# First version of a fused four-layer adapter chain in raw Bass: folded weights, split float32r matmuls, hand-placed SBUF overlays and semaphores across all five engines

A Trainium2 kernel in raw Bass, reviewed for correctness before it was run.

## The reference

~~~python
import numpy as np
import jax
import jax.numpy as jnp
def _softmax(x, axis=-1):
    return jax.nn.softmax(x, axis=axis)
def _gelu(x):
    return jax.nn.gelu(x, approximate=True)
def _silu(x):
    return jax.nn.silu(x)
def _sigmoid(x):
    return jax.nn.sigmoid(x)
def _layernorm(x, axis=-1, eps=1e-05):
    m = jnp.mean(x, axis=axis, keepdims=True)
    v = jnp.var(x, axis=axis, keepdims=True)
    return (x - m) / jnp.sqrt(v + eps)
def _scatter_add(tgt, idx, src, axis=0):
    return tgt.at[idx].add(src)
def _segment_sum(src, seg, n):
    return jax.ops.segment_sum(src, seg, n)
kernel_name = 'mk_cond_resid_d4_seqx_r8_1dbbbb'
def setup_inputs(seed: int=0):
    np.random.seed(seed)
    _w = jnp.asarray
    def _rec_inputs():
        import jax
        import jax.numpy as jnp
        _rk = jax.random.key(seed)
        x = -0.000125 + 0.9999 * jax.random.normal(jax.random.fold_in(_rk, 1), (8, 128, 512), jnp.float32)
        _lenS = 128 - jax.random.randint(jax.random.fold_in(_rk, 7), (8,), 0, max(1, 128 // 4) + 1, jnp.int32)
        _lenS2 = 128 - jax.random.randint(jax.random.fold_in(_rk, 8), (8,), 0, max(1, 128 // 4) + 1, jnp.int32)
        condB_codebook = -0.0625 + 0.715345 * jax.random.normal(jax.random.fold_in(_rk, 11), (8,), jnp.float32)
        itok_B_3_7 = jax.random.randint(jax.random.fold_in(_rk, 12), (8,), 3, 8, jnp.int32)
        itok_B_0_2 = jax.random.randint(jax.random.fold_in(_rk, 13), (8,), 0, 3, jnp.int32)
        itok_B_0_7 = jax.random.randint(jax.random.fold_in(_rk, 14), (8,), 0, 8, jnp.int32)
        return (x, condB_codebook, itok_B_3_7, itok_B_0_2, itok_B_0_7)
    x, condB_codebook, itok_B_3_7, itok_B_0_2, itok_B_0_7 = _rec_inputs()
    def _L0_cond_setup():
        import jax, jax.numpy as jnp
        import numpy as np
        GROUP = 128
        LORA_ALPHA = 32.0
        LORA_RANK = 64
        key = jax.random.key(seed)
        k1, k2, k3, k4 = jax.random.split(key, 4)
        O, I = (512, 512)
        x = jax.random.normal(k1, (4, 256, I), dtype=jnp.float32)
        weight = jax.random.normal(k2, (O, I), dtype=jnp.float32) * 0.02
        wg = weight.reshape(O, I // GROUP, GROUP)
        scale_log = jnp.log(jnp.clip(jnp.max(jnp.abs(wg), axis=2, keepdims=True), 1e-05))
        codebook = jnp.array([-1.0, -0.25, 0.0, 1.0], dtype=jnp.float32)
        lora_A = jax.random.normal(k3, (LORA_RANK, I), dtype=jnp.float32) * 0.02
        lora_B = jax.random.normal(k4, (O, LORA_RANK), dtype=jnp.float32) * 0.02
        return {'x': x, 'weight': weight, 'scale_log': scale_log, 'codebook': codebook, 'lora_A': lora_A, 'lora_B': lora_B}
    _L0_cond_all = _L0_cond_setup()
    _L0_cond_in = {k: v for k, v in _L0_cond_all.items() if k in ('weight', 'scale_log', 'lora_A', 'lora_B')}
    del _L0_cond_all
    def _L1_cond_setup():
        import jax, jax.numpy as jnp
        import numpy as np
        RANK = 16
        ALPHA = 16.0
        SCALING = ALPHA / RANK
        N_ADAPTERS = 8
        IN_F = 512
        OUT_F = 512
        BATCH = 4
        SEQ = 256
        key = jax.random.key(seed)
        kx, ka, kb, ki = jax.random.split(key, 4)
        x = jax.random.normal(kx, (BATCH, SEQ, IN_F), dtype=jnp.float32)
        A = jax.random.normal(ka, (N_ADAPTERS, OUT_F, RANK), dtype=jnp.float32) * 0.02
        B = jax.random.normal(kb, (N_ADAPTERS, RANK, IN_F), dtype=jnp.float32) * 0.02
        adapter_ids = jax.random.randint(ki, (BATCH,), 0, N_ADAPTERS, dtype=jnp.int32)
        return {'x': x, 'A': A, 'B': B, 'adapter_ids': adapter_ids}
    _L1_cond_all = _L1_cond_setup()
    _L1_cond_in = {k: v for k, v in _L1_cond_all.items() if k in ('A', 'B')}
    del _L1_cond_all
    def _L2_cond_setup():
        import jax, jax.numpy as jnp
        import numpy as np
        B, S, D_IN, D_OUT = (4, 256, 512, 512)
        R, NUM_LABELERS = (32, 5)
        LORA_SCALING = 16 / 32
        key = jax.random.key(seed)
        k1, k2, k3, k4, k5 = jax.random.split(key, 5)
        x = jax.random.normal(k1, (B, S, D_IN), dtype=jnp.float32)
        labeler_index = jax.random.randint(k2, (B,), 0, NUM_LABELERS, dtype=jnp.int64)
        W = jax.random.normal(k3, (D_OUT, D_IN), dtype=jnp.float32) * 0.02
        lora_A = jax.random.normal(k4, (NUM_LABELERS, D_IN, R), dtype=jnp.float32) * 0.02
        lora_B_w = jax.random.normal(k5, (D_OUT, R), dtype=jnp.float32) * 0.02
        return {'x': x, 'labeler_index': labeler_index, 'W': W, 'lora_A': lora_A, 'lora_B_w': lora_B_w}
    _L2_cond_all = _L2_cond_setup()
    _L2_cond_in = {k: v for k, v in _L2_cond_all.items() if k in ('W', 'lora_A', 'lora_B_w')}
    del _L2_cond_all
    def _L3_cond_setup():
        import jax, jax.numpy as jnp
        import numpy as np
        TOP_K = 2
        LANG_BIAS = 5.0
        SCALING = 32.0 / 16.0
        LANGUAGE_PAD_ID = -1
        key = jax.random.key(seed)
        ks = jax.random.split(key, 6)
        B, T, D, O, E, R = (4, 256, 512, 512, 8, 16)
        x = jax.random.normal(ks[0], (B, T, D), dtype=jnp.float32)
        language_ids = jax.random.randint(ks[1], (B,), 0, E).astype(jnp.int64)
        W = jax.random.normal(ks[2], (O, D), dtype=jnp.float32) * (1.0 / np.sqrt(D))
        Wr = jax.random.normal(ks[3], (E, D), dtype=jnp.float32) * (1.0 / np.sqrt(D))
        A = jax.random.normal(ks[4], (E, R, D), dtype=jnp.float32) * (1.0 / np.sqrt(D))
        Bm = jax.random.normal(ks[5], (O, R), dtype=jnp.float32) * 0.0
        Bm = jnp.broadcast_to(Bm, (E, O, R)) + jax.random.normal(ks[5], (E, O, R), dtype=jnp.float32) * 0.02
        return {'x': x, 'language_ids': language_ids, 'W': W, 'Wr': Wr, 'A': A, 'B': Bm}
    _L3_cond_all = _L3_cond_setup()
    _L3_cond_in = {k: v for k, v in _L3_cond_all.items() if k in ('W', 'Wr', 'A', 'B')}
    del _L3_cond_all
    return {'x': x, 'condB_codebook': condB_codebook, 'itok_B_3_7': itok_B_3_7, 'itok_B_0_2': itok_B_0_2, 'itok_B_0_7': itok_B_0_7, 'L0_cond_weight': _L0_cond_in['weight'], 'L0_cond_scale_log': _L0_cond_in['scale_log'], 'L0_cond_lora_A': _L0_cond_in['lora_A'], 'L0_cond_lora_B': _L0_cond_in['lora_B'], 'L1_cond_A': _L1_cond_in['A'], 'L1_cond_B': _L1_cond_in['B'], 'L2_cond_W': _L2_cond_in['W'], 'L2_cond_lora_A': _L2_cond_in['lora_A'], 'L2_cond_lora_B_w': _L2_cond_in['lora_B_w'], 'L3_cond_W': _L3_cond_in['W'], 'L3_cond_Wr': _L3_cond_in['Wr'], 'L3_cond_A': _L3_cond_in['A'], 'L3_cond_B': _L3_cond_in['B']}
def reference(x, condB_codebook, itok_B_3_7, itok_B_0_2, itok_B_0_7, L0_cond_weight, L0_cond_scale_log, L0_cond_lora_A, L0_cond_lora_B, L1_cond_A, L1_cond_B, L2_cond_W, L2_cond_lora_A, L2_cond_lora_B_w, L3_cond_W, L3_cond_Wr, L3_cond_A, L3_cond_B):
    import jax
    import jax.numpy as jnp
    def _L0_cond_ref(x, weight, scale_log, codebook, lora_A, lora_B):
        import jax, jax.numpy as jnp
        import numpy as np
        GROUP = 128
        LORA_ALPHA = 32.0
        LORA_RANK = 64
        O, I = weight.shape
        lora_delta = lora_B @ lora_A * (LORA_ALPHA / LORA_RANK)
        cb = codebook / jnp.clip(jnp.max(jnp.abs(codebook)), 1e-08)
        scale = jnp.exp(scale_log)
        wg = (weight + lora_delta).reshape(O, I // GROUP, GROUP)
        normalized = wg / scale
        thresholds = (cb[:-1] + cb[1:]) * 0.5
        idx = jnp.searchsorted(thresholds, normalized, side='left')
        quantized = cb[idx]
        w = jax.lax.stop_gradient(quantized - normalized) + normalized
        w_q = (w * scale).reshape(O, I)
        w_eff = w_q + lora_delta
        return x @ w_eff.T
    def _L1_cond_ref(x, A, B, adapter_ids):
        import jax, jax.numpy as jnp
        import numpy as np
        RANK = 16
        ALPHA = 16.0
        SCALING = ALPHA / RANK
        N_ADAPTERS = 8
        IN_F = 512
        OUT_F = 512
        BATCH = 4
        SEQ = 256
        B_sel = B[adapter_ids]
        A_sel = A[adapter_ids]
        Bx = jnp.einsum('bni,bri->bnr', x, B_sel)
        out = jnp.einsum('bnr,bor->bno', Bx, A_sel)
        return out * SCALING
    def _L2_cond_ref(x, labeler_index, W, lora_A, lora_B_w):
        import jax, jax.numpy as jnp
        import numpy as np
        B, S, D_IN, D_OUT = (4, 256, 512, 512)
        R, NUM_LABELERS = (32, 5)
        LORA_SCALING = 16 / 32
        base = jnp.einsum('bsi,oi->bso', x, W)
        labelers_A = lora_A[labeler_index]
        low = jnp.einsum('bsi,bir->bsr', x, labelers_A)
        delta = jnp.einsum('bsr,or->bso', low, lora_B_w) * LORA_SCALING
        return base + delta
    def _L3_cond_ref(x, language_ids, W, Wr, A, B):
        import jax, jax.numpy as jnp
        import numpy as np
        TOP_K = 2
        LANG_BIAS = 5.0
        SCALING = 32.0 / 16.0
        LANGUAGE_PAD_ID = -1
        base = jnp.einsum('btd,od->bto', x, W)
        E = Wr.shape[0]
        logits = jnp.einsum('btd,ed->bte', x.astype(jnp.float32), Wr.astype(jnp.float32))
        expert_targets = language_ids
        valid = expert_targets >= 0
        tgt = jnp.where(valid, expert_targets, 0)
        bias = jax.nn.one_hot(tgt, E, dtype=logits.dtype) * LANG_BIAS
        bias = jnp.where(valid[:, None], bias, 0.0)
        logits = logits + bias[:, None, :]
        topw, topi = jax.lax.top_k(logits, TOP_K)
        weights = jax.nn.softmax(topw, axis=-1)
        gates = jnp.sum(jax.nn.one_hot(topi, E, dtype=weights.dtype) * weights[..., None], axis=-2)
        gates = gates.astype(x.dtype)
        h = jnp.einsum('btd,erd->bter', x, A)
        lora_out = jnp.einsum('bter,bte,eor->bto', h, gates, B)
        return base + SCALING * lora_out
    x = x + _L0_cond_ref(x, L0_cond_weight, L0_cond_scale_log, condB_codebook, L0_cond_lora_A, L0_cond_lora_B)
    x = x + _L1_cond_ref(x, L1_cond_A, L1_cond_B, itok_B_3_7)
    x = x + _L2_cond_ref(x, itok_B_0_2, L2_cond_W, L2_cond_lora_A, L2_cond_lora_B_w)
    x = x + _L3_cond_ref(x, itok_B_0_7, L3_cond_W, L3_cond_Wr, L3_cond_A, L3_cond_B)
    return x
_drawn_inputs = setup_inputs
def setup_inputs(seed=0):
    import zlib
    import numpy as np
    out = dict(_drawn_inputs(seed))
    spreads = {}
    factors = {'L2_cond_lora_A': 2.829, 'L2_cond_lora_B_w': 2.823, 'L3_cond_Wr': 3.993}
    for name, (base, spread) in spreads.items():
        noise = np.random.default_rng([zlib.crc32(name.encode()), seed]).standard_normal(out[name].shape)
        drawn = base * np.exp(spread * noise) if base else spread * noise
        out[name] = jnp.asarray(drawn.astype(out[name].dtype))
    for name, factor in factors.items():
        out[name] = (out[name] * factor).astype(out[name].dtype)
    return out
~~~

## The kernel

A first version; none has passed the check yet.

The kernel folds four residual layers into combined matrices: (I+W3)ᵀ with router and expert columns, then times (I+W2)ᵀ, then times the quantised first layer, so each batch row needs one main product plus small rank corrections. Every matmul operand is split into high and low float32r halves and, outside `add_v`, multiplied in three passes to stay near fp32. ScalarE makes high halves, VectorE and GpSimd make low halves, and PSUM banks rotate through a fixed list of uses. The codebook quantiser is a nested threshold sum shared by VectorE and ScalarE, with unrelated split work slotted between its steps.

~~~python
from contextlib import ExitStack
import concourse.bass as bass
from concourse import mybir
F32 = mybir.dt.float32
F32R = mybir.dt.float32r
I32 = mybir.dt.int32
U32 = mybir.dt.uint32
ALU = mybir.AluOpType
ACT = mybir.ActivationFunctionType
AX = mybir.AxisListType
P = 128
HI, LO = 0, 1
PASSES = ((HI, HI), (HI, LO), (LO, HI))
def layer_chain(nc, x, codebook, adapter_id, labeler_id, language_id, W0, scale_log, LA0, LB0, A1, B1, W2, L2, R2,
                W3, Wr, A3, B3, out):
    NB, T, D = x.shape
    KT = D // P
    G = KT
    RL0 = LA0.shape[0]
    RA = A1.shape[2]
    RB = L2.shape[2]
    E, RE = A3.shape[0], A3.shape[1]
    NC = E + E * RE
    V = RB + RA
    QW = D + NC
    RW = QW + NB * V
    RP = RW // 3
    XW = QW + D
    NCB = codebook.shape[0]
    assert (T, D, NC, V, RB * KT, NCB, E) == (P, 512, 136, 48, P, 8, 8) and RW % 3 == 0
    LORA0_SCALE, L2_SCALE, L3_SCALE, LANG_BIAS = 0.5, 0.5, 2.0, 5.0
    LO_ROW = 64
    VW = LO_ROW + V
    NS, NOUT = 3, 3
    ctx = ExitStack()
    with ctx:
        at = [(nc.sbuf_base + 63) // 64 * 64]
        def put(name, shape, dt, offset):
            return nc.alloc_sbuf_tensor_at(name, shape, dt, offset=offset)
        def sb(name, shape, dt=F32):
            n = 4
            for s in shape[1:]:
                n *= s
            offset = at[0]
            at[0] += (n + 63) // 64 * 64
            assert at[0] <= nc.sbuf_top, (name, at[0], nc.sbuf_top)
            return put(name, shape, dt, offset), offset
        w0, w0_at = sb("w0", [P, KT, D])
        w2, w2_at = sb("w2", [P, KT, D])
        w3, w3_at = sb("w3", [P, KT, D])
        x_a, xa_at = sb("x_first_half", [P, NB // 2, D])
        x_b = put("x_second_half", [P, NB // 2, D], F32, w3_at)
        early_at = at[0]
        lb, _ = sb("lb", [P, KT, RL0])
        la, _ = sb("la", [RL0, D])
        la_s, _ = sb("la_split", [RL0, 2, D], F32R)
        lbt_s, _ = sb("lbt_split", [RL0, 2, D], F32R)
        a3, _ = sb("a3", [P, D])
        b1, _ = sb("b1", [P, D])
        l2, _ = sb("l2", [P, KT, NB, RB])
        early_end = at[0]
        l2_s = put("l2_split", [P, 2, KT, NB * RB], F32R, early_at)
        r2_x = put("r2_scaled", [P, KT, KT, RB], F32, early_at + 2 * KT * NB * RB * 4)
        wr, _ = sb("wr", [E, D])
        a1, _ = sb("a1", [P, KT, NB, RA])
        r2, _ = sb("r2", [P, KT, RB])
        b3, _ = sb("b3", [P, KT, E, RE])
        xt, _ = sb("xt_split", [P, 2, NB, KT, T], F32R)
        w0_s, _ = sb("w0_split", [P, 2, KT, D], F32R)
        pc, _ = sb("p3c_w2_then_r", [P, 2, KT, XW], F32R)
        qc, _ = sb("qc_split", [P, 2, KT, RW], F32R)
        a1_s, _ = sb("a1_split", [P, 2, KT, P], F32R)
        r2_s, _ = sb("r2_split", [P, 2, KT, P], F32R)
        b3t = put("b3t_split", [P, 2, D], F32R, w3_at)
        al_raw = put("al_raw", [P, 2, 2, P], F32, w3_at + 2 * D * 4)
        al_s = put("al_split", [P, 2, 2, P], F32R, w3_at + 3 * D * 4)
        t1 = put("t1_split", [P, 2, QW], F32R, w2_at)
        t2 = put("t2_split", [P, 2, QW], F32R, xa_at)
        s_hi = put("s_hi", [VW, NS, QW], F32R, early_at)
        s_lo = put("s_lo", [V, NS, QW], F32R, early_at + NS * QW * 4)
        assert early_end - early_at >= 2 * NS * QW * 4, (early_end - early_at)
        outs = put("out_rows", [P, NOUT, D], F32, w0_at)
        ld, _ = sb("ld", [P, KT, D])
        nrm, _ = sb("normalized", [P, 2, KT, P])
        acc, acc_at = sb("level_sum", [P, 2, KT, P])
        bia, _ = sb("level_biased", [P, 2, KT, P])
        ident, _ = sb("ident", [P, P])
        diag, _ = sb("diag", [P, 2, NB, RA])
        iota_i, _ = sb("iota_i", [P, E], I32)
        iota, _ = sb("iota", [P, E])
        ids_a, _ = sb("ids_adapter", [1, NB], I32)
        ids_l, _ = sb("ids_labeler", [1, NB], I32)
        lang_i, _ = sb("lang_i", [P, NB], I32)
        lang, _ = sb("lang", [P, NB])
        lbias, _ = sb("lang_bias", [P, NB, E])
        cb, _ = sb("cb", [P, NCB])
        cbn, _ = sb("cbn", [P, NCB])
        thr, _ = sb("thr", [P, NCB])
        step, _ = sb("step", [P, NCB])
        tiny, _ = sb("tiny", [P, 4])
        slog, _ = sb("slog", [P, KT, G])
        scale, _ = sb("scale", [P, KT, G])
        rscale, _ = sb("rscale", [P, KT, G])
        vn = put("v_rows", [P, 2, P], F32R, acc_at)
        vt = put("v_cols", [P, 2, T], F32R, acc_at + 2 * P * 4)
        lg, _ = sb("logits", [P, E])
        top, _ = sb("top", [P, 8])
        top_i, _ = sb("top_i", [P, 8], U32)
        top_f, _ = sb("top_f", [P, 8])
        gw, _ = sb("gate_weights", [P, 8])
        gate, _ = sb("gate", [P, 3, E])
        hg = put("h_gated", [P, 2, E * RE], F32, acc_at + 4 * P * 4)
        hgt = put("hgt_split", [P, 2, T], F32R, acc_at + 6 * P * 4)
        ps = ctx.enter_context(nc.psum_tensor("ps", [P, 8, 512], F32))
        def sem(name):
            return ctx.enter_context(nc.semaphore(name))
        ld_ids, ld_lang, ld_cb, ld_scale, ld_lb, ld_la, ld_w3, ld_w2 = (
            sem(f"loaded_{n}") for n in ("ids", "lang", "cb", "scale", "lb", "la", "w3", "w2"))
        ld_w0 = [sem(f"loaded_w0_{i}") for i in range(2)]
        ld_wr, ld_a3, ld_b3, ld_r2, ld_b1, ld_l2, ld_a1 = (
            sem(f"loaded_{n}") for n in ("wr", "a3", "b3", "r2", "b1", "l2", "a1"))
        ld_x = [sem(f"loaded_x_{i}") for i in range(2)]
        s_loaded = [sem(f"s_loaded_{i}") for i in range(NS)]
        stored = [sem(f"stored_{i}") for i in range(NOUT)]
        made = sem("constants_made")
        s_zeroed = sem("s_rows_zeroed")
        eye3, eye2 = sem("w3_plus_identity"), sem("w2_plus_identity")
        eye_ld = sem("ld_plus_identity")
        w2_hi, w2_lo = sem("w2_hi"), sem("w2_lo")
        la_hi, la_lo = sem("la_hi"), sem("la_lo")
        a1_hi, a1_lo = sem("a1_hi"), sem("a1_lo")
        l2_hi, l2_lo = sem("l2_hi"), sem("l2_lo")
        l2_laid = sem("l2_laid_out")
        r2_hi, r2_lo = sem("r2_hi"), sem("r2_lo")
        al_masked = sem("al_masked")
        filled, high, low = sem("bank_filled"), sem("bank_high"), sem("bank_low")
        exped, dve_chain = sem("scale_exp"), sem("dve_chain")
        q_n, q_sum, q_bias, q_err, q_fin = (sem(f"quant_{n}") for n in ("normal", "sum", "bias", "err", "fin"))
        w0_hi, w0_lo = sem("w0_hi"), sem("w0_lo")
        small_done, v_hi, v_lo, vt_up, vt_copied, z_done = (
            sem(n) for n in ("small_done", "v_hi", "v_lo", "v_turned", "v_copied", "z_done"))
        gap_ready, exp_done, hg_ready, hgt_up, hgt_hi, hgt_lo, main_done, out_copied = (
            sem(n) for n in ("gap_ready", "exp_done", "hg_ready", "hg_turned", "hgt_hi", "hgt_lo", "main_done",
                             "out_copied"))
        USES = (["lbt", "c0", "c1"] + [f"ld{i}" for i in range(KT)] + [f"p3_{i}" for i in range(KT)]
                + [f"qc{i}{h}" for i in range(KT) for h in "ab"] + [f"x{b}" for b in range(NB)]
                + ["b1t", "b3t", "al", "t2a", "t2b", "t1a", "t1b"]
                + [f"r{g}{c}" for g in range(G) for c in range(3)])
        AT = {n: i for i, n in enumerate(USES)}
        def bank(name):
            return ps[:, AT[name] % 8]
        def place(name):
            u = ps[:, AT[name] % 8]
            if name == "lbt":
                return u[0:RL0, :], lbt_s[:, :, :], LORA0_SCALE
            if name[0] == "c":
                j = 2 * int(name[1])
                return (u[:, 0:2 * NC].rearrange("p (k n) -> p k n", k=2), pc[:, :, j:j + 2, D:QW], 1.0)
            if name.startswith("p3"):
                return u, pc[:, :, int(name[3]), 0:D], 1.0
            if name.startswith("qc"):
                i = int(name[2])
                return (u, qc[:, :, i, 0:D], 1.0) if name[3] == "a" else (u[:, 0:NC], qc[:, :, i, D:QW], 1.0)
            if name[0] == "x":
                return u.rearrange("p (k t) -> p k t", k=KT), xt[:, :, int(name[1])], 1.0
            if name == "b1t":
                dst = qc[:, :, :, QW:RW].rearrange("p s k (b v) -> p s k b v", v=V)[:, :, :, :, RB:V]
                return u.rearrange("p (k b r) -> p k b r", k=KT, b=NB), dst, 1.0
            if name == "b3t":
                return u, b3t[:, :, :], L3_SCALE
            if name[0] == "t":
                t = t1 if name[1] == "1" else t2
                return (u, t[:, :, 0:D], 1.0) if name[2] == "a" else (u[:, 0:NC], t[:, :, D:QW], 1.0)
            if name[0] == "r":
                c = int(name[2])
                return u[:, 0:RP], pc[:, :, int(name[1]), c * RP:(c + 1) * RP], 1.0
            raise KeyError(name)
        MAIN, SMALL, VT_BANK, HGT_BANK = [0, 1, 6], [2, 7], 5, 4
        l2_cols = qc[:, :, :, QW:RW].rearrange("p s k (b v) -> p s k b v", v=V)[:, :, :, :, 0:RB]
        block = ctx.enter_context(nc.Block())
        @block.sync
        def _(sp):
            def rows(w):
                return w.rearrange("(k p) n -> p k n", p=P)
            sp.dma_start(ids_a[:], adapter_id.rearrange("(a n) -> a n", a=1)).then_inc(ld_ids, 16)
            sp.dma_start(ids_l[:], labeler_id.rearrange("(a n) -> a n", a=1)).then_inc(ld_ids, 16)
            sp.dma_start(lb[:], rows(LB0)).then_inc(ld_lb, 16)
            sp.dma_start(la[:], LA0).then_inc(ld_la, 16)
            sp.dma_start(cb[:], codebook.partition_broadcast(P)).then_inc(ld_cb, 16)
            sp.dma_start(slog[:], scale_log.rearrange("(k p) g a -> p k (g a)", p=P)).then_inc(ld_scale, 16)
            for i in range(2):
                sp.dma_start(w0[:, 2 * i:2 * i + 2], rows(W0)[:, 2 * i:2 * i + 2]).then_inc(ld_w0[i], 16)
            sp.dma_start(wr[:], Wr).then_inc(ld_wr, 16)
            sp.dma_start(a3[:], A3.rearrange("e r d -> (e r) d")).then_inc(ld_a3, 16)
            sp.dma_start(w3[:], rows(W3)).then_inc(ld_w3, 16)
            sp.dma_start(w2[:], rows(W2)).then_inc(ld_w2, 16)
            sp.dma_start(x_a[:], x[0:NB // 2].rearrange("b t d -> t b d")).then_inc(ld_x[0], 16)
            sp.wait_ge(ld_ids, 32)
            chosen = [sp.value_load(ids_a[0:1, b:b + 1], min_val=0, max_val=A1.shape[0] - 1) for b in range(NB)]
            for b in range(NB):
                sp.dma_start(b1[b * RA:(b + 1) * RA, :],
                             B1[bass.ds(chosen[b], 1)].rearrange("e r d -> (e r) d")).then_inc(ld_b1, 16)
            for b in range(NB):
                which = sp.value_load(ids_l[0:1, b:b + 1], min_val=0, max_val=L2.shape[0] - 1)
                sp.dma_start(l2[:, :, b, :], L2[bass.ds(which, 1)].rearrange("e (k p) r -> p (e k) r", p=P))\
                  .then_inc(ld_l2, 16)
            sp.wait_ge(filled, AT[f"p3_{KT - 1}"] + 1)
            sp.dma_start(x_b[:], x[NB // 2:NB].rearrange("b t d -> t b d")).then_inc(ld_x[1], 16)
            for b in range(NB):
                sp.dma_start(a1[:, :, b, :],
                             A1[bass.ds(chosen[b], 1)].rearrange("e (k p) r -> p (e k) r", p=P))\
                  .then_inc(ld_a1, 16)
            sp.dma_start(r2[:], rows(R2)).then_inc(ld_r2, 16)
            for k in range(KT):
                sp.dma_start(b3[:, k], B3.rearrange("e (k p) r -> k p e r", p=P)[k]).then_inc(ld_b3, 16)
            sp.dma_start(lang_i[:], language_id.partition_broadcast(P)).then_inc(ld_lang, 16)
            sp.wait_ge(low, AT["t2b"] + 1)
            sp.wait_ge(s_zeroed, 1)
            for s in range(NS):
                for dst, half in ((s_hi[0:RB, s], HI), (s_hi[LO_ROW:LO_ROW + RB, s], HI), (s_lo[0:RB, s], LO)):
                    sp.dma_start(dst.bitcast(F32), t2[0:RB, half].bitcast(F32)).then_inc(s_loaded[s], 16)
            sp.wait_ge(low, AT["t1b"] + 1)
            for b in range(NB + NOUT):
                if b < NB:
                    if b >= NS:
                        sp.wait_ge(z_done, b - NS + 1)
                    s = b % NS
                    for dst, half in ((s_hi[RB:V, s], HI), (s_hi[LO_ROW + RB:VW, s], HI), (s_lo[RB:V, s], LO)):
                        sp.dma_start(dst.bitcast(F32), t1[b * RA:(b + 1) * RA, half].bitcast(F32)).then_inc(s_loaded[s], 16)
                o = b - NOUT
                if o >= 0:
                    sp.wait_ge(out_copied, o + 1)
                    sp.dma_start(out[o], outs[:, o % NOUT]).then_inc(stored[o % NOUT], 16)
            for s in range(NOUT):
                sp.wait_ge(stored[s], 16 * len(range(s, NB, NOUT)))
        @block.gpsimd
        def _(pool):
            pool.memset(ident[:], 0.0).then_inc(made, 1)
            pool.memset(diag[:], 1.0).then_inc(made, 1)
            pool.iota(iota_i[:], [[1, E]], base=0, channel_multiplier=0).then_inc(made, 1)
            pool.wait_ge(made, 2)
            pool.affine_select(out=ident[:], in_=ident[:], compare_op=ALU.not_equal, fill=1.0, base=0,
                               pattern=[[-1, P]], channel_multiplier=1).then_inc(made, 1)
            pool.affine_select(out=diag[:], in_=diag[:], compare_op=ALU.is_ge, fill=0.0, base=RB - 1,
                               pattern=[[-P, 2], [RB, NB], [0, RA]], channel_multiplier=-1).then_inc(made, 1)
            pool.wait_ge(made, 5)
            pool.affine_select(out=diag[:], in_=diag[:], compare_op=ALU.is_ge, fill=0.0, base=0,
                               pattern=[[P, 2], [-RB, NB], [0, RA]], channel_multiplier=1).then_inc(made, 1)
            pool.wait_ge(ld_w3, 16)
            for k in range(KT):
                pool.tensor_tensor(w3[:, k, k * P:(k + 1) * P], w3[:, k, k * P:(k + 1) * P], ident[:], ALU.add)\
                    .then_inc(eye3, 1)
            pool.wait_ge(ld_w2, 16)
            for k in range(KT):
                pool.tensor_tensor(w2[:, k, k * P:(k + 1) * P], w2[:, k, k * P:(k + 1) * P], ident[:], ALU.add)\
                    .then_inc(eye2, 1)
            for k in range(KT):
                pool.wait_ge(w2_hi, k + 1)
                pool.tensor_tensor(pc[:, LO, k, QW:XW], w2[:, k], pc[:, HI, k, QW:XW].bitcast(F32), ALU.subtract)\
                    .then_inc(w2_lo, 1)
            for k in range(KT):
                pool.wait_ge(high, AT[f"ld{k}"] + 1)
                pool.tensor_tensor(ld[:, k, k * P:(k + 1) * P], ld[:, k, k * P:(k + 1) * P], ident[:], ALU.add)\
                    .then_inc(eye_ld, 1)
            def finish(g):
                cols = w0[:, :, g * P:(g + 1) * P]
                pool.wait_ge(q_err, g + 1)
                pool.tensor_tensor(cols, cols, nrm[:, g % 2], ALU.add).then_inc(q_fin, 1)
                pool.wait_ge(q_fin, 3 * g + 1)
                pool.tensor_tensor(cols, cols, scale[:, :, g:g + 1].to_broadcast([P, KT, P]), ALU.mult)\
                    .then_inc(q_fin, 1)
                pool.wait_ge(q_fin, 3 * g + 2)
                if g == 0:
                    pool.wait_ge(eye_ld, KT)
                pool.tensor_tensor(cols, cols, ld[:, :, g * P:(g + 1) * P], ALU.add).then_inc(q_fin, 1)
            finish(0)
            finish(1)
            pool.wait_ge(l2_hi, 1)
            pool.tensor_tensor(l2_s[:, LO], l2[:].rearrange("p k b r -> p k (b r)"), l2_s[:, HI].bitcast(F32),
                               ALU.subtract).then_inc(l2_lo, 1)
            pool.wait_ge(a1_hi, 1)
            pool.tensor_tensor(a1_s[:, LO].rearrange("p k n -> p (k n)"),
                               a1[:].rearrange("p k b r -> p (k b r)"),
                               a1_s[:, HI].rearrange("p k n -> p (k n)").bitcast(F32), ALU.subtract)\
                .then_inc(a1_lo, 1)
            finish(2)
            finish(3)
            pool.wait_ge(low, AT["al"] + 1)
            for half in (HI, LO):
                pool.tensor_tensor(al_s[:, half], al_raw[:, half], diag[:].rearrange("p h b r -> p h (b r)"), ALU.mult)\
                    .then_inc(al_masked, 1)
            pool.wait_ge(filled, AT["al"] + 1)
            pool.memset(s_hi[RB:LO_ROW].bitcast(F32), 0.0).then_inc(s_zeroed, 1)
        @block.scalar
        def _(act):
            def hi_of(name):
                act.wait_ge(filled, AT[name] + 1)
                if name[:2] == "ld":
                    act.activation(ld[:, int(name[2])], bank(name), ACT.Copy).then_inc(high, 1)
                elif name == "al":
                    act.activation(al_s[:, HI], bank(name)[:, 0:2 * P].rearrange("p (h n) -> p h n", h=2), ACT.Copy)\
                        .then_inc(high, 1)
                else:
                    src, dst, by = place(name)
                    act.activation(dst[:, HI], src, ACT.Copy, scale=by).then_inc(high, 1)
            def add_step(pair, s):
                for par in range(2):
                    act.wait_ge(q_sum, 14 * pair + 2 * s + par + 1)
                    act.activation(bia[:, par], acc[:, par], ACT.Identity, bias=step[:, 5 - s:6 - s])\
                        .then_inc(q_bias, 1)
            def w0_high(g):
                act.wait_ge(q_fin, 3 * g + 3)
                act.activation(w0_s[:, HI, :, g * P:(g + 1) * P], w0[:, :, g * P:(g + 1) * P], ACT.Copy)\
                    .then_inc(w0_hi, 1)
            act.wait_ge(ld_scale, 16)
            act.activation(scale[:], slog[:], ACT.Exp).then_inc(exped, 1)
            act.wait_ge(ld_la, 16)
            act.activation(la_s[:, HI], la[:], ACT.Copy).then_inc(la_hi, 1)
            for n in ["lbt", "c0", "c1"] + [f"ld{i}" for i in range(KT)]:
                hi_of(n)
            todo = ([f"p3_{i}" for i in range(KT)] + ["w2"] * KT + [f"qc{i}{h}" for i in range(KT) for h in "ab"])
            def fill():
                if not todo:
                    return
                n = todo.pop(0)
                if n == "w2":
                    k = KT - 1 - todo.count("w2")
                    act.wait_ge(eye2, KT)
                    act.activation(pc[:, HI, k, QW:XW], w2[:, k], ACT.Copy).then_inc(w2_hi, 1)
                else:
                    hi_of(n)
            for pair in range(2):
                for s in range(6):
                    add_step(pair, s)
                    fill()
                if pair == 0:
                    act.wait_ge(ld_l2, 16 * NB)
                    act.wait_ge(filled, AT[f"ld{KT - 1}"] + 1)
                    act.activation(l2_s[:, HI], l2[:].rearrange("p k b r -> p k (b r)"), ACT.Copy).then_inc(l2_hi, 1)
                    w0_high(0)
                    w0_high(1)
            while todo:
                fill()
            act.wait_ge(ld_a1, 16 * NB)
            act.activation(a1_s[:, HI], a1[:].rearrange("p k b r -> p k (b r)"), ACT.Copy).then_inc(a1_hi, 1)
            act.wait_ge(ld_r2, 16)
            act.activation(r2_x[:], r2[:, :, None, :].to_broadcast([P, KT, KT, RB]), ACT.Copy, scale=L2_SCALE)\
                .then_inc(r2_hi, 1)
            act.wait_ge(r2_hi, 1)
            act.activation(r2_s[:, HI], r2_x[:].rearrange("p k c r -> p k (c r)"), ACT.Copy).then_inc(r2_hi, 1)
            for b in range(NB):
                hi_of(f"x{b}")
                if b == 3:
                    w0_high(2)
                    w0_high(3)
            for n in ["b1t", "b3t", "al", "t2a", "t2b", "t1a", "t1b"] + [f"r{g}{c}" for g in range(G) for c in range(3)]:
                hi_of(n)
            def v_high(b):
                act.wait_ge(small_done, b + 1)
                if b >= 2:
                    act.wait_ge(vt_up, b - 1)
                act.activation(vn[:, b % 2, 0:V], ps[:, SMALL[b % 2], NC:NC + V], ACT.Copy).then_inc(v_hi, 1)
            def v_turned(b):
                act.wait_ge(vt_up, b + 1)
                if b >= 2:
                    act.wait_ge(z_done, b - 1)
                act.activation(vt[0:VW, b % 2], ps[0:VW, VT_BANK, 0:T], ACT.Copy).then_inc(vt_copied, 1)
            def gate_exp(b):
                act.wait_ge(gap_ready, b + 1)
                act.activation(gw[:, 1:2], gw[:, 0:1], ACT.Exp).then_inc(exp_done, 1)
            def hgt_high(b):
                act.wait_ge(hgt_up, b + 1)
                if b >= 1:
                    act.wait_ge(main_done, b)
                act.activation(hgt[:, HI], ps[:, HGT_BANK, 0:T], ACT.Copy).then_inc(hgt_hi, 1)
            def out_copy(b):
                act.wait_ge(main_done, b + 1)
                if b >= NOUT:
                    act.wait_ge(stored[b % NOUT], 16 * (b // NOUT))
                act.activation(outs[:, b % NOUT], ps[:, MAIN[b % 3]], ACT.Copy).then_inc(out_copied, 1)
            for b in range(NB + 1):
                if b < NB:
                    v_high(b)
                if b >= 1:
                    hgt_high(b - 1)
                if b < NB:
                    v_turned(b)
                if b >= 1:
                    out_copy(b - 1)
                if b < NB:
                    gate_exp(b)
        @block.vector
        def _(dve):
            chain = [0]
            def link(ins):
                chain[0] += 1
                ins.then_inc(dve_chain, 1)
                dve.wait_ge(dve_chain, chain[0])
            def lo_of(name):
                dve.wait_ge(high, AT[name] + 1)
                if name[:2] == "ld":
                    k = int(name[2])
                    if k % 2 == 0:
                        dve.wait_ge(ld_w0[k // 2], 16)
                    dve.tensor_tensor(w0[:, k], bank(name), w0[:, k], ALU.add).then_inc(low, 1)
                elif name == "al":
                    src = bank(name)[:, 0:2 * P].rearrange("p (h n) -> p h n", h=2)
                    link(dve.tensor_copy(al_raw[:, HI], al_s[:, HI].bitcast(F32)))
                    dve.tensor_tensor(al_raw[:, LO], src, al_raw[:, HI], ALU.subtract).then_inc(low, 1)
                else:
                    src, dst, by = place(name)
                    hi = dst[:, HI].bitcast(F32)
                    if by == 1.0:
                        dve.tensor_tensor(dst[:, LO], src, hi, ALU.subtract).then_inc(low, 1)
                    else:
                        dve.scalar_tensor_tensor(dst[:, LO], src, by, hi, ALU.mult, ALU.subtract).then_inc(low, 1)
            dve.wait_ge(ld_cb, 16)
            link(dve.tensor_reduce(tiny[:, 0:1], cb[:], AX.X, ALU.max))
            link(dve.tensor_reduce(tiny[:, 1:2], cb[:], AX.X, ALU.min))
            link(dve.tensor_scalar(tiny[:, 1:2], tiny[:, 1:2], -1.0, 1e-8, ALU.mult, ALU.max))
            link(dve.tensor_tensor(tiny[:, 0:1], tiny[:, 0:1], tiny[:, 1:2], ALU.max))
            link(dve.reciprocal(tiny[:, 2:3], tiny[:, 0:1]))
            link(dve.tensor_scalar(cbn[:], cb[:], tiny[:, 2:3], None, ALU.mult))
            link(dve.tensor_tensor(thr[:, 0:7], cbn[:, 0:7], cbn[:, 1:8], ALU.add))
            link(dve.tensor_scalar(thr[:, 0:7], thr[:, 0:7], 0.5, None, ALU.mult))
            link(dve.tensor_tensor(step[:, 0:7], cbn[:, 1:8], cbn[:, 0:7], ALU.subtract))
            link(dve.tensor_tensor(thr[:, 2:3], thr[:, 2:3], thr[:, 1:2], ALU.max))
            link(dve.tensor_tensor(thr[:, 2:3], thr[:, 2:3], thr[:, 3:4], ALU.min))
            link(dve.tensor_tensor(thr[:, 1:2], thr[:, 1:2], thr[:, 3:4], ALU.min))
            link(dve.tensor_tensor(thr[:, 0:1], thr[:, 0:1], thr[:, 1:2], ALU.min))
            link(dve.tensor_tensor(thr[:, 4:5], thr[:, 4:5], thr[:, 5:6], ALU.min))
            link(dve.tensor_tensor(thr[:, 4:5], thr[:, 4:5], thr[:, 3:4], ALU.max))
            link(dve.tensor_tensor(thr[:, 5:6], thr[:, 5:6], thr[:, 3:4], ALU.max))
            link(dve.tensor_tensor(thr[:, 6:7], thr[:, 6:7], thr[:, 5:6], ALU.max))
            dve.wait_ge(exped, 1)
            link(dve.reciprocal(rscale[:], scale[:]))
            dve.wait_ge(la_hi, 1)
            dve.tensor_tensor(la_s[:, LO], la[:], la_s[:, HI].bitcast(F32), ALU.subtract).then_inc(la_lo, 1)
            for n in ["lbt", "c0", "c1"] + [f"ld{i}" for i in range(KT)]:
                lo_of(n)
            todo = [f"p3_{i}" for i in range(KT)] + [f"qc{i}{h}" for i in range(KT) for h in "ab"]
            def normal(g):
                dve.wait_ge(low, AT[f"ld{KT - 1}"] + 1)
                if g >= 2:
                    dve.wait_ge(q_fin, 3 * (g - 2) + 1)
                dve.tensor_tensor(nrm[:, g % 2], w0[:, :, g * P:(g + 1) * P],
                                  rscale[:, :, g:g + 1].to_broadcast([P, KT, P]), ALU.mult).then_inc(q_n, 1)
            def level(pair, s):
                i = 6 - s
                for par in range(2):
                    n = nrm[:, par].rearrange("p k n -> p (k n)")
                    a = acc[:, par].rearrange("p k n -> p (k n)")
                    if s == 0:
                        dve.wait_ge(q_n, 2 * pair + par + 1)
                        if pair:
                            dve.wait_ge(q_err, par + 1)
                        dve.tensor_scalar(a, n, thr[:, i:i + 1], step[:, i:i + 1], ALU.is_gt, ALU.mult)\
                            .then_inc(q_sum, 1)
                    else:
                        dve.wait_ge(q_bias, 12 * pair + 2 * (s - 1) + par + 1)
                        b = bia[:, par].rearrange("p k n -> p (k n)")
                        dve.scalar_tensor_tensor(a, n, thr[:, i:i + 1], b, ALU.is_gt, ALU.mult).then_inc(q_sum, 1)
            def error_of(pair):
                for par in range(2):
                    g = 2 * pair + par
                    dve.wait_ge(q_sum, 14 * pair + 12 + par + 1)
                    dve.scalar_tensor_tensor(w0[:, :, g * P:(g + 1) * P], acc[:, par], cbn[:, 0:1], nrm[:, par],
                                             ALU.add, ALU.subtract).then_inc(q_err, 1)
            def w0_low(g):
                dve.wait_ge(w0_hi, g + 1)
                cols = slice(g * P, (g + 1) * P)
                dve.tensor_tensor(w0_s[:, LO, :, cols], w0[:, :, cols], w0_s[:, HI, :, cols].bitcast(F32),
                                  ALU.subtract).then_inc(w0_lo, 1)
            for pair in range(2):
                normal(2 * pair)
                normal(2 * pair + 1)
                for s in range(7):
                    level(pair, s)
                    if todo:
                        if pair == 0 and s > 3:
                            continue
                        lo_of(todo.pop(0))
                error_of(pair)
                if pair == 0:
                    w0_low(0)
                    w0_low(1)
            while todo:
                lo_of(todo.pop(0))
            dve.wait_ge(r2_hi, 2)
            dve.tensor_tensor(r2_s[:, LO], r2_x[:].rearrange("p k c r -> p k (c r)"), r2_s[:, HI].bitcast(F32),
                              ALU.subtract).then_inc(r2_lo, 1)
            dve.wait_ge(l2_lo, 1)
            for half in (HI, LO):
                dve.tensor_copy(l2_cols[:, half], l2_s[:, half].bitcast(F32).rearrange("p k (b r) -> p k b r", r=RB))\
                    .then_inc(l2_laid, 1)
            for b in range(NB):
                lo_of(f"x{b}")
                if b == 3:
                    w0_low(2)
                    w0_low(3)
            for n in ["b1t", "b3t", "al", "t2a", "t2b", "t1a", "t1b"]:
                lo_of(n)
            link(dve.memset(vn[:].bitcast(F32), 0.0))
            dve.wait_ge(ld_lang, 16)
            dve.wait_ge(made, 3)
            link(dve.tensor_copy(lang[:], lang_i[:]))
            link(dve.tensor_copy(iota[:], iota_i[:]))
            for b in range(NB):
                link(dve.tensor_scalar(lbias[:, b], iota[:], lang[:, b:b + 1], LANG_BIAS, ALU.is_equal, ALU.mult))
            for n in [f"r{g}{c}" for g in range(G) for c in range(3)]:
                lo_of(n)
            def v_low(b):
                dve.wait_ge(v_hi, b + 1)
                dve.tensor_tensor(vn[:, b % 2, LO_ROW:VW], ps[:, SMALL[b % 2], NC:NC + V],
                                  vn[:, b % 2, 0:V].bitcast(F32), ALU.subtract).then_inc(v_lo, 1)
            def hgt_low(b):
                dve.wait_ge(hgt_hi, b + 1)
                dve.tensor_tensor(hgt[:, LO], ps[:, HGT_BANK, 0:T], hgt[:, HI].bitcast(F32), ALU.subtract)\
                    .then_inc(hgt_lo, 1)
            def gates(b):
                small = ps[:, SMALL[b % 2]]
                dve.wait_ge(z_done, b + 1)
                link(dve.tensor_tensor(lg[:], small[:, 0:E], lbias[:, b], ALU.add))
                link(dve.max(top[:], lg[:]))
                dve.tensor_tensor(gw[:, 0:1], top[:, 1:2], top[:, 0:1], ALU.subtract).then_inc(gap_ready, 1)
                link(dve.max_index(top_i[:], top[:], lg[:]))
                link(dve.tensor_copy(top_f[:], top_i[:]))
                dve.wait_ge(exp_done, b + 1)
                link(dve.tensor_scalar(gw[:, 2:3], gw[:, 1:2], 1.0, None, ALU.add))
                link(dve.reciprocal(gw[:, 3:4], gw[:, 2:3]))
                link(dve.tensor_tensor(gw[:, 4:5], gw[:, 1:2], gw[:, 3:4], ALU.mult))
                link(dve.tensor_scalar(gate[:, 0], iota[:], top_f[:, 0:1], gw[:, 3:4], ALU.is_equal, ALU.mult))
                link(dve.tensor_scalar(gate[:, 1], iota[:], top_f[:, 1:2], gw[:, 4:5], ALU.is_equal, ALU.mult))
                link(dve.tensor_tensor(gate[:, 2], gate[:, 0], gate[:, 1], ALU.add))
                if b >= 2:
                    dve.wait_ge(hgt_up, b - 1)
                dve.tensor_tensor(hg[:, b % 2].rearrange("p (e r) -> p e r", e=E),
                                  small[:, E:NC].rearrange("p (e r) -> p e r", e=E),
                                  gate[:, 2, :, None].to_broadcast([P, E, RE]), ALU.mult).then_inc(hg_ready, 1)
            for b in range(NB + 1):
                if b < NB:
                    v_low(b)
                if b >= 1:
                    hgt_low(b - 1)
                if b < NB:
                    gates(b)
        @block.tensor
        def _(pe):
            def use(name):
                u = AT[name]
                if u >= 8:
                    pe.wait_ge(low, u - 7)
            def split(name):
                pe.wait_ge(low, AT[name] + 1)
            def product(dst, terms, last=True):
                n = 0
                for lhs, rhs in terms:
                    for a, b in PASSES:
                        mm = pe.matmul(dst, lhs(a), rhs(b), start=(n == 0), stop=(n == 3 * len(terms) - 1))
                        n += 1
                return mm
            use("lbt")
            pe.wait_ge(made, 4)
            pe.wait_ge(ld_lb, 16)
            for k in range(KT):
                mm = pe.transpose(bank("lbt")[0:RL0, k * P:(k + 1) * P], lb[:, k], ident[:])
            mm.then_inc(filled, 1)
            pe.wait_ge(ld_wr, 16)
            pe.wait_ge(ld_a3, 16)
            for j in range(2):
                for i in range(2):
                    k = 2 * j + i
                    pe.transpose(bank(f"c{j}")[:, i * NC:i * NC + E], wr[:, k * P:(k + 1) * P], ident[0:E, 0:E])
                    mm = pe.transpose(bank(f"c{j}")[:, i * NC + E:(i + 1) * NC], a3[:, k * P:(k + 1) * P], ident[:])
                mm.then_inc(filled, 1)
            split("lbt")
            pe.wait_ge(la_lo, 1)
            for k in range(KT):
                product(bank(f"ld{k}"), [(lambda s, k=k: lbt_s[:, s, k * P:(k + 1) * P], lambda s: la_s[:, s])])\
                    .then_inc(filled, 1)
            pe.wait_ge(eye3, KT)
            for m in range(KT):
                use(f"p3_{m}")
                for k in range(KT):
                    mm = pe.transpose(bank(f"p3_{m}")[:, k * P:(k + 1) * P], w3[:, k, m * P:(m + 1) * P], ident[:])
                mm.then_inc(filled, 1)
            pe.wait_ge(w2_lo, KT)
            split(f"p3_{KT - 1}")
            def w2_cols(m, i):
                return lambda s: pc[:, s, m, QW + i * P:QW + (i + 1) * P]
            def p3c(m, a, b):
                return lambda s: pc[:, s, m, a:b]
            def qcv(m, a, b):
                return lambda s: qc[:, s, m, a:b]
            for i in range(KT):
                for h, a, b in (("a", 0, D), ("b", D, QW)):
                    use(f"qc{i}{h}")
                    product(bank(f"qc{i}{h}")[:, 0:b - a], [(w2_cols(m, i), p3c(m, a, b)) for m in range(KT)])\
                        .then_inc(filled, 1)
            for b in range(NB):
                use(f"x{b}")
                if b % 4 == 0:
                    pe.wait_ge(ld_x[b // 4], 16)
                src = (x_a, x_b)[b // 4]
                for k in range(KT):
                    mm = pe.transpose(bank(f"x{b}")[:, k * P:(k + 1) * P], src[:, b % 4, k * P:(k + 1) * P], ident[:])
                mm.then_inc(filled, 1)
            use("b1t")
            pe.wait_ge(ld_b1, 16 * NB)
            for k in range(KT):
                mm = pe.transpose(bank("b1t")[:, k * P:(k + 1) * P], b1[:, k * P:(k + 1) * P], ident[:])
            mm.then_inc(filled, 1)
            use("b3t")
            pe.wait_ge(ld_b3, 16 * KT)
            for k in range(KT):
                mm = pe.transpose(bank("b3t")[:, k * P:(k + 1) * P], b3[:, k].rearrange("p e r -> p (e r)"), ident[:])
            mm.then_inc(filled, 1)
            use("al")
            pe.wait_ge(l2_lo, 1)
            pe.wait_ge(a1_lo, 1)
            for h in range(2):
                mm = product(bank("al")[:, h * P:(h + 1) * P],
                             [(lambda s, k=k, h=h: l2_s[:, s, k, h * P:(h + 1) * P],
                               lambda s, k=k: a1_s[:, s, k]) for k in range(KT)])
            mm.then_inc(filled, 1)
            pe.wait_ge(r2_lo, 1)
            for h, a, b in (("a", 0, D), ("b", D, QW)):
                use(f"t2{h}")
                product(bank(f"t2{h}")[:, 0:b - a],
                        [(lambda s, m=m: r2_s[:, s, m], p3c(m, a, b))
                         for m in range(KT)]).then_inc(filled, 1)
            split("t2b")
            pe.wait_ge(al_masked, 2)
            for h, a, b in (("a", 0, D), ("b", D, QW)):
                use(f"t1{h}")
                product(bank(f"t1{h}")[:, 0:b - a],
                        [(lambda s, m=m: a1_s[:, s, m], qcv(m, a, b)) for m in range(KT)]
                        + [(lambda s, q=q: al_s[:, s, q], lambda s, a=a, b=b: t2[:, s, a:b]) for q in range(2)])\
                    .then_inc(filled, 1)
            split("b1t")
            pe.wait_ge(l2_laid, 2)
            for g in range(G):
                pe.wait_ge(w0_lo, g + 1)
                for c in range(3):
                    use(f"r{g}{c}")
                    product(bank(f"r{g}{c}")[:, 0:RP],
                            [(lambda s, m=m: w0_s[:, s, m, g * P:(g + 1) * P], qcv(m, c * RP, (c + 1) * RP))
                             for m in range(KT)]).then_inc(filled, 1)
            row = 2 * KT * XW
            def small_cols(b, k, s):
                base = pc[:, s, k, D:QW]
                return bass.AP(base.tensor, base.offset, [[row, P], [NC + b * V, 2], [1, NC]])
            def small(b, ks):
                for k in ks:
                    for n, (u, w) in enumerate(PASSES):
                        mm = pe.matmul(ps[:, SMALL[b % 2], 0:2 * NC], xt[:, u, b, k], small_cols(b, k, w),
                                       start=(k == 0 and n == 0), stop=(k == KT - 1 and n == 2))
                if KT - 1 in ks:
                    mm.then_inc(small_done, 1)
            def main(b, ks):
                for k in ks:
                    for n, (u, w) in enumerate(PASSES):
                        pe.matmul(ps[:, MAIN[b % 3]], xt[:, u, b, k], pc[:, w, k, 0:D],
                                  start=(k == 0 and n == 0), stop=False, skip_group_check=True)
            def turn_v(b):
                pe.wait_ge(v_lo, b + 1)
                if b >= 1:
                    pe.wait_ge(vt_copied, b)
                pe.transpose(ps[0:VW, VT_BANK, 0:T].bitcast(F32), vn[:, b % 2, 0:VW].bitcast(F32), ident[:])\
                    .then_inc(vt_up, 1)
            def add_v(b):
                pe.wait_ge(vt_copied, b + 1)
                pe.wait_ge(s_loaded[b % NS], 48 * (b // NS + 2))
                s = b % NS
                for c, (dst, a, e) in enumerate(((ps[:, SMALL[b % 2], 0:NC], D, QW), (ps[:, MAIN[b % 3]], 0, D))):
                    pe.matmul(dst, vt[0:VW, b % 2], s_hi[:, s, a:e], start=False, stop=False, skip_group_check=True)
                    mm = pe.matmul(dst, vt[0:V, b % 2], s_lo[:, s, a:e], start=False, stop=(c == 0),
                                   skip_group_check=True)
                mm.then_inc(z_done, 1)
            def turn_hg(b):
                pe.wait_ge(hg_ready, b + 1)
                if b >= 1:
                    pe.wait_ge(hgt_lo, b)
                pe.transpose(ps[:, HGT_BANK, 0:T], hg[:, b % 2], ident[:]).then_inc(hgt_up, 1)
            def add_experts(b):
                pe.wait_ge(hgt_lo, b + 1)
                for n, (u, w) in enumerate(PASSES):
                    mm = pe.matmul(ps[:, MAIN[b % 3]], hgt[:, u], b3t[:, w], start=False, stop=(n == 2),
                                   skip_group_check=True)
                mm.then_inc(main_done, 1)
            split(f"r{G - 2}2")
            for b in range(NB):
                if b >= 2:
                    pe.wait_ge(hg_ready, b - 1)
                if b >= 3:
                    pe.wait_ge(out_copied, b - 2)
                if b == 0:
                    small(b, range(KT - 1))
                    main(b, range(KT - 1))
                    split(f"r{G - 1}2")
                    small(b, [KT - 1])
                    main(b, [KT - 1])
                    turn_v(b)
                else:
                    small(b, range(KT))
                    main(b, range(2))
                    turn_v(b)
                    turn_hg(b - 1)
                    main(b, range(2, KT))
                    add_experts(b - 1)
                add_v(b)
            turn_hg(NB - 1)
            add_experts(NB - 1)
_INS = ["x", "condB_codebook", "itok_B_3_7", "itok_B_0_2", "itok_B_0_7", "L0_cond_weight", "L0_cond_scale_log",
        "L0_cond_lora_A", "L0_cond_lora_B", "L1_cond_A", "L1_cond_B", "L2_cond_W", "L2_cond_lora_A",
        "L2_cond_lora_B_w", "L3_cond_W", "L3_cond_Wr", "L3_cond_A", "L3_cond_B"]
def kernel(**inputs):
    import numpy as np
    import concourse.bacc as bacc
    from concourse.bass_utils import run_bass_kernel_spmd
    nc = bacc.Bacc("TRN2", target_bir_lowering=False, num_devices=1)
    arrays, args = {}, []
    for name in _INS:
        a = np.ascontiguousarray(inputs[name])
        arrays[f"in_{name}"] = a
        args.append(nc.dram_tensor(f"in_{name}", a.shape, mybir.dt.from_np(a.dtype), kind="ExternalInput").ap())
    out = nc.dram_tensor("out_dram", inputs["x"].shape, F32, kind="ExternalOutput").ap()
    layer_chain(nc, *args, out)
    r = run_bass_kernel_spmd(nc, [arrays], core_ids=[0])
    return r.results[0]["out_dram"]
~~~

## The check

The check is the build for the chip, then a run in the instruction-level simulator with its race detector on. The run must end, and the outputs must be finite and agree with the reference within bounds. The ways it can end:

A. it passes
B. a data race: two accesses to the same memory (SBUF, PSUM or DRAM) that nothing orders, a PSUM bank conflict among them
C. a semaphore race: a wait that different increments can meet, or an increment or clear that is not ordered with a wait and can change what the wait sees
D. deadlock or hang: instructions wait on each other for ever, whether the build finds the cycle, the simulator stops, or the run times out
E. NaN or inf turns up in an output or on the way
F. wrong values: finite, but they differ from the reference by more than the check allows
G. a read of memory that was never written or still holds another tile's data, or an access out of bounds
H. the build refuses the kernel: no space, an operand or instruction that the hardware rules do not allow, or a check of the builder such as low-precision accumulation
I. the chip stops the program with an error

## The review, before the run

**PSUM rotation.** `filled`, `high` and `low` each rise once per entry of `USES`, in list order, on PE, ScalarE and VectorE respectively. `use` waits `low >= u - 7`, so a bank is rewritten only after both readers finish. In the main loop, banks 2 and 0 are free after `split(f"r{G - 2}2")`. Bank 5 is free after the split on `r32`. Safe.

**SBUF space and overlays.** The tiles sum to about 209,984 bytes, against roughly 212,992 usable. This is tight but plausible.
- `l2_s` over `la_s`/`lbt_s` is guarded by `act.wait_ge(filled, AT[f"ld{KT - 1}"] + 1)`.
- `x_b` over `w3` waits for `p3_3`.
- `b3t` and `al_*` over `x_b` follow the x transposes through `filled`.
- `s_hi`/`s_lo` need 15,552 bytes of 19,456, and their old readers finish before `low` of `t2b`.
- `r` over `pc` is written only after the PE's last read of the old columns.

**DMA counts.** `s_loaded[s]` gets 48 from `t2` plus 48 per trip. The wait `48 * (b // NS + 2)` matches, and slot reuse waits `z_done`. `stored` and `out_copied` also agree.

**Quantiser numerics.** The min/max edits to `thr` reproduce the root-3, then 1/5, then 0/2/4/6 binary search on an unsorted codebook. The resulting thresholds are monotone, so the nested sum telescopes. `q_sum` is 14 per pair, `q_bias` 12 per pair and `q_fin` 3 per group; the arithmetic is consistent.

**Same-engine hazards.** VectorE chains go through `link`. GpSimd waits `made` and `q_fin` between dependent steps. No unordered pair was found.

**ScalarE against GpSimd around the first quantiser pair.** This is the place that deserves the least trust. ScalarE's `todo` is `p3_0..p3_3`, then four `"w2"` entries, then the `qc` pieces. In pair 0, `for s in range(6)` calls `fill()` six times. Those calls take the four p3 entries and two `"w2"` entries, leaving `w2_hi` at 2.

ScalarE then writes `l2_s` and enters `w0_high(0)`, which does `act.wait_ge(q_fin, 3 * g + 3)`, that is `q_fin >= 3`. Only `finish(0)` on GpSimd raises `q_fin` to 3.

GpSimd runs in program order, and before `finish(0)` it has `for k in range(KT): pool.wait_ge(w2_hi, k + 1)`. At k=2 it needs `w2_hi >= 3`. The third `"w2"` copy sits in ScalarE's pair-1 fills, behind `w0_high(0)` and `w0_high(1)`.

So ScalarE waits for GpSimd's `q_fin` while GpSimd waits for ScalarE's `w2_hi`. No other engine raises either semaphore, and timing cannot change the order.

The others then stall:
- VectorE finishes `error_of(0)` and stops in `w0_low(0)` on `w0_hi >= 1`.
- PE finishes the p3 transposes and stops on `pe.wait_ge(w2_lo, KT)` with `w2_lo` at 2.
- SP issues its remaining loads and stops on `low >= AT["t2b"] + 1`.

Draining every `"w2"` entry before `w0_high(0)` would break the cycle, since those copies need only `eye2`.

**Could something fail earlier?** Before the stall the work is loads, codebook preparation, the lora product, the c and p3 splits, and quantiser pair 0. Each cross-engine read there has a wait on its producer. No unwritten bytes are read: the c banks are filled over all 272 columns and `lbt` is read on 64 partitions only. A builder refusal is the main rival, through the SBUF margin or through float32r operands filled by a bitcast DMA (`s_hi`, `s_lo`).

**After the stall point.** The main-loop waits (`v_hi`, `vt_up`, `z_done`, `hg_ready`, `hgt_lo`, `main_done`) trace without a second cycle for b = 0, 1 and 2.

Chances: A 2%, B 3%, C 1%, D 86%, E 1%, F 1%, G 1%, H 4%, I 1%.

Forecast: D.

## The result

The version deadlocked.

~~~text
DeadlockException: Deadlock detected!
simulate(): machine quiescent with 27 timeline(s) still parked — deadlock:
  core 0 I-1311: parked on SemWait { wait: SyncWait { sync_type: semaphore, id: 131, ant_name: Some("w2_lo"), wait_mode: sem_ge_imm, wait_value: Some(4), wait_reg: None }, receive_overhead_ns: 12 }
  core 0 I-370: parked on SemWait { wait: SyncWait { sync_type: semaphore, id: 144, ant_name: Some("bank_low"), wait_mode: sem_ge_imm, wait_value: Some(32), wait_reg: None }, receive_overhead_ns: 0 }
  core 0 I-456: parked on SemWait { wait: SyncWait { sync_type: semaphore, id: 130, ant_name: Some("w2_hi"), wait_mode: sem_ge_imm, wait_value: Some(3), wait_reg: None }, receive_overhead_ns: 35 }
  core 0 I-458: parked on DeviceAcquire { device: Engine { engine: Pool, component: WAIT_STAGE }, role: OTHER, parts: DeviceParts { mask: 65535, mode: 0 } }
  core 0 I-460: parked on DeviceAcquire { device: Engine { engine: Pool, component: WAIT_STAGE }, role: OTHER, parts: DeviceParts { mask: 65535, mode: 0 } }
  core 0 I-462: parked on DeviceAcquire { device: Engine { engine: Pool, component: WAIT_STAGE }, role: OTHER, parts: DeviceParts { mask: 65535, mode: 0 } }
  core 0 I-464: parked on DeviceAcquire { device: Engine { engine: Pool, component: WAIT_STAGE }, role: OTHER, parts: DeviceParts { mask: 65535, mode: 0 } }
  core 0 I-466: parked on DeviceAcquire { device: Engine { engine: Pool, component: WAIT_STAGE }, role: OTHER, parts: DeviceParts { mask: 65535, mode: 0 } }
  core 0 I-468: parked on DeviceAcquire { device: Engine { engine: Pool, component: WAIT_STAGE }, role: OTHER, parts: DeviceParts { mask: 65535, mode: 0 } }
  core 0 I-470: parked on DeviceAcquire { device: Engine { engine: Pool, component: WAIT_STAGE }, role: OTHER, parts: DeviceParts { mask: 65535, mode: 0 } }
  core 0 I-472: parked on DeviceAcquire { device: Engine { engine: Pool, component: WAIT_STAGE }, role: OTHER, parts: DeviceParts { mask: 65535, mode: 0 } }
  core 0 I-561: parked on SemWait { wait: SyncWait { sync_type: semaphore, id: 151, ant_name: Some("quant_fin"), wait_mode: sem_ge_imm, wait_value: Some(3), wait_reg: None }, receive_overhead_ns: 8 }
  core 0 I-563: parked on DeviceAcquire { device: Engine { engine: Activation, component: WAIT_STAGE }, role: OTHER, parts: DeviceParts { mask: 65535, mode: 0 } }
  core 0 I-565: parked on DeviceAcquire { device: Engine { engine: Activation, component: WAIT_STAGE }, role: OTHER, parts: DeviceParts { mask: 65535, mode: 0 } }
[cut]
~~~

## The repair

A later version passed the same check. Against the failing version:

~~~diff
--- before.py
+++ after.py
@@ -289,6 +289,7 @@
             for half in (HI, LO):
                 pool.tensor_tensor(al_s[:, half], al_raw[:, half], diag[:].rearrange("p h b r -> p h (b r)"), ALU.mult)\
                     .then_inc(al_masked, 1)
+            pool.wait_ge(al_masked, 2)
             pool.wait_ge(filled, AT["al"] + 1)
             pool.memset(s_hi[RB:LO_ROW].bitcast(F32), 0.0).then_inc(s_zeroed, 1)
         @block.scalar
@@ -334,6 +335,8 @@
                     add_step(pair, s)
                     fill()
                 if pair == 0:
+                    fill()
+                    fill()
                     act.wait_ge(ld_l2, 16 * NB)
                     act.wait_ge(filled, AT[f"ld{KT - 1}"] + 1)
                     act.activation(l2_s[:, HI], l2[:].rearrange("p k b r -> p k (b r)"), ACT.Copy).then_inc(l2_hi, 1)
~~~

## Which parts matter

Each of these was run through the same check:

- only the part of the repair at lines 292 to 292 (from `pool.wait_ge(filled, AT["al"] + 1)`) of the failing version: deadlocked, as before
- only the part of the repair at lines 337 to 337 (from `act.wait_ge(ld_l2, 16 * NB)`) of the failing version: failed with a data race ("RaceCondition: Serialization hazard (Pool instruction with Q7 core 2 writing SBUF partitions 32-47 then Pool instruction with Q7 core 0 writing SBUF partitions 32-47): the earlier instruction is Pool instruction #43 and engine Pool is only synchronized with Pool instructions through #41 when the current instruction issues; two Q7 cores both reading, or both writing, the same 16 SBUF partitions at the same time can corrupt data and hang the Pool engine (seen on trn2 hardware). Make the Pool engine wait for the earlier instruction's completion before it is")

## Why

**The fault.** Two in-order engines each wait for something the other has placed further down its own program.

**ScalarE, in code order.**
- `todo` starts with four p3 names, followed by `["w2"] * KT`.
- The loop `for s in range(6)` in pair 0 calls `fill()` six times. These calls take `p3_0` to `p3_3` and two `"w2"` entries, so `w2_hi` stands at 2.
- The `if pair == 0:` block comes next. After the `l2_s` copy it calls `w0_high(0)`, whose first line is `act.wait_ge(q_fin, 3 * g + 3)`, that is `q_fin >= 3`.
- The third and fourth `"w2"` entries come only after that, in the fills of pair 1.

**GpSimd, in code order.**
- The loop with `pool.wait_ge(w2_hi, k + 1)` comes before `finish(0)`. At k = 2 it needs 3.
- The `eye_ld` additions follow, and then `finish(0)`, whose three instructions are the first to raise `q_fin`.

GpSimd stops at `w2_hi >= 3`, and the increment it needs lies behind ScalarE's `w0_high(0)`. ScalarE stops at `q_fin >= 3`, and the increments it needs lie behind GpSimd's wait. No other engine raises either semaphore.

**The message.** The tool prints both ends: `w2_hi` with value 3 and `quant_fin` with value 3. The entries on Pool and Activation `WAIT_STAGE` are instructions held on those two engines.

Two other entries are bystanders. `w2_lo` with value 4 is the tensor engine at `pe.wait_ge(w2_lo, KT)`. `bank_low` with value 32 is the sync engine at `sp.wait_ge(low, AT["t2b"] + 1)`, since `AT["t2b"]` is 31. The output is cut, so VectorE's stop is not shown. By the code it is `w0_low(0)`, waiting for `w0_hi`.

**What cures it.** The two added `fill()` calls in the `if pair == 0:` block take the last two `"w2"` entries before `w0_high(0)`. Those copies need only `eye2`, which GpSimd raises before its `w2_hi` loop. This is a real cure: the needed work now comes before the wait.

**A second cycle behind the first.** This is read from the code and was not run.
- In pair 1 of the failing version, ScalarE's fills would be `w2`, `w2`, then `qc0a` after `add_step(1, 2)`.
- VectorE runs `level(1, 0)` and then `lo_of` on `qc0a`, which waits for that high half. Only later does it run `level(1, 1)`.
- ScalarE's `add_step(1, 1)` waits for `level(1, 1)`, so the two would block each other.

With the added fills, `qc0a` follows `add_step(1, 0)`, and this cycle goes too. Postponing the two `w0_high` calls into pair 1 instead would not move `qc0a`, and would itself block: VectorE's `w0_low(0)` waits for `w0_hi` before `level(1, 0)`, and `add_step(1, 0)` waits for `level(1, 0)`.

**The other repaired line.** `pool.wait_ge(al_masked, 2)` has nothing to do with the deadlock: with that part alone the run deadlocked as before. It cures a separate fault that the deadlock hid. With the fills alone, the check reported a serialization hazard between two Pool writes to partitions 32-47.

The memset `s_hi[RB:LO_ROW]` covers partitions 32 to 63, and it directly follows two masking multiplies over 128 partitions. The wait on `filled` between them says nothing about those multiplies. The bytes differ; the tool objects because Q7 core 2 and Q7 core 0 both write the same 16 partitions. The wait orders the multiplies before the memset, so it is a cure as well. Both parts are needed for a pass.

**Not settled.** The tool's numbers #43 and #41 do not state their base. Taking #43 as the second masking multiply rests on program order and the partitions. No run shows the pair-1 cycle by itself.

## On a chip

The deadlock would hang a chip too: the cycle lies in the semaphore waits of two in-order instruction streams, and the Trainium skill's "Debugging Trainium Hangs" gives unsatisfiable semaphore waits as a usual cause of kernel-level hangs. For the hidden Pool hazard, the tool message itself says that such overlap can corrupt data and hang the Pool engine and was seen on trn2 hardware. No chip run is shown.

## The review in hindsight

The review was right, and it named the exact cycle. The deciding step was to count ScalarE's list against its slots: six fills take "the four p3 entries and two `"w2"` entries, leaving `w2_hi` at 2". It then set that against GpSimd's `w2_hi >= 3` ahead of `finish(0)`. Its remedy, draining the `"w2"` entries before `w0_high(0)`, is what the repair does.

It has two real flaws, neither touching the forecast. "GpSimd waits `made` and `q_fin` between dependent steps. No unordered pair was found." looked only for data dependence. The final memset starts at partition 32 right after two full-height multiplies, with no wait on `al_masked`. The run with only the fills shows that this pair is refused.

The section "After the stall point" went straight to the main loop. Applying the same count to pair 1 would have shown `qc0a` filled only after `add_step(1, 2)`, while VectorE asks for it after `level(1, 0)`.

## What to carry to other kernels

When work from a list is slotted between the steps of another chain, count which entries each slot takes on every engine, and check that no wait stands ahead of an entry its producer needs. After finding one deadlock, go on tracing as if it were cured, because it hides whatever lies behind it. Consecutive GpSimd instructions are not ordered across the Q7 cores (the Trainium skill's "GPSIMD Engine Reference"), so when the start partition changes between two of them, check for a wait on the earlier one's completion even if they touch different bytes.
